# A change to a kernel

A Trainium2 kernel in raw Bass. Each change is traced through the code before it is run; then its result is given, and at the end why.

## The inputs

The reference program's inputs, by name, type and shape:

~~~text
x: float32 [8, 256, 256]
ctx_1024: float32 [8, 77, 256]
L0_xattn_sa_wq: float32 [256, 256]
L0_xattn_sa_bq: float32 [256]
L0_xattn_sa_wk: float32 [256, 256]
L0_xattn_sa_bk: float32 [256]
L0_xattn_sa_wv: float32 [256, 256]
L0_xattn_sa_bv: float32 [256]
L0_xattn_sa_wo: float32 [256, 256]
L0_xattn_sa_bo: float32 [256]
L0_xattn_ca_wq: float32 [256, 256]
L0_xattn_ca_bq: float32 [256]
L0_xattn_ca_wk: float32 [256, 256]
L0_xattn_ca_bk: float32 [256]
L0_xattn_ca_wv: float32 [256, 256]
L0_xattn_ca_bv: float32 [256]
L0_xattn_ca_wo: float32 [256, 256]
L0_xattn_ca_bo: float32 [256]
L0_xattn_ln1_g: float32 [256]
L0_xattn_ln1_b: float32 [256]
L0_xattn_ln2_g: float32 [256]
L0_xattn_ln2_b: float32 [256]
L0_xattn_ln3_g: float32 [256]
L0_xattn_ln3_b: float32 [256]
L0_xattn_router_w: float32 [256, 8]
L0_xattn_router_b: float32 [8]
L0_xattn_e_w1: float32 [8, 256, 1024]
L0_xattn_e_b1: float32 [8, 1024]
L0_xattn_e_w2: float32 [8, 1024, 256]
L0_xattn_e_b2: float32 [8, 256]
~~~

## The kernel

This version passes the check below. Parts that the changes do not touch are left out, as marked.

~~~python
from contextlib import ExitStack
import concourse.bass as bass
from concourse import mybir
ALU = mybir.AluOpType
ACT = mybir.ActivationFunctionType
AX = mybir.AxisListType.X
F32 = mybir.dt.float32
BF16 = mybir.dt.bfloat16
I32 = mybir.dt.int32
U32 = mybir.dt.uint32
P = 128
B, S, D = 8, 256, 256
H = 16
HD = D // H
SE = 77
E, FF, TOPK = 8, 1024, 2
T = B * S
QT_N = S // P
DC = D // P
FC = FF // P
HC = H // DC
STRIPS = 4
# ... lines 23 to 27 left out
NDUMMY = NBLK - T * TOPK // P
XS_ROWS = E * REGION + NDUMMY * P
Y_PAD = T * TOPK
Y_ROWS = Y_PAD + (E + NDUMMY) * P
# ... lines 32 to 37 stand in the diff
def a_unit(m):
    c, r = divmod(m, 6)
# ... lines 40 to 46 stand in the diff
    def __init__(self, n, at, had):
        self.bank, self.filled, self.had = n % 2, at(n + 1), had
class Unit:
    def __init__(self, what, n, pos, at, at_half, freed, after):
        self.kind, self.b, self.m = what
        self.bank, self.turn = pos % SB, n % 2
        self.done, self.turn_done, self.freed, self.after = at(n + 1), at_half(n // 2 + 1), freed, after
# ... lines 54 to 81 stand in the diff
        nonlocal bank_n, unit_n, o_had
        at_bank = lambda n: n if i is None else i * bank_step + n
        at_unit = lambda n: n if i is None else i * unit_step + n
        at_half = lambda n: n if i is None else i * (unit_step // 2) + n
        units, pos, upto = {}, 0, None
        for name, what in steps:
            if name == "scores":
                kind, b, m = what
                k = pos % SB
                units[what[0], m] = Unit(what, unit_n, pos, at_unit, at_half, None if s_had[k] is None else at_unit(s_had[k] + 1),
                                         o_had if m == 0 else None)
                s_had[k] = unit_n
                if m == 0:
                    o_had = (kind, b)
                unit_n, pos = unit_n + 1, pos + 1
                upto = at_unit(unit_n)
            if name in ("scores", "turn", "values"):
                yield name, units[what[0], what[2]], None
            elif name in no_bank:
                yield name, what, upto
            else:
# ... lines 103 to 106 left out
                yield name, what, w
    def batches(t):
        return [x if 0 <= x < B else None for x in (t + 1, t + 2, t, t - 1)]
    for t in range(-2, TURN0):
        yield from numbered(turn_steps(*batches(t)), None, 0, 0)
    steady = list(turn_steps(*batches(TURN0)))
    per_bank = sum(name not in no_bank | {"scores", "turn", "values"} for name, _ in steady)
    assert per_bank % 2 == 0 and unit_n % 2 == 0
    yield "enter", None, None
# ... lines 116 to 121 left out
    yield from numbered(turn_steps(t + 1, t + 2, t, t - 1), i, per_bank, UNITS)
    assert bank_n - bank_0 == per_bank and unit_n - unit_0 == UNITS
    assert s_0 == [n - unit_n for n in s_had] and had_0 == [name for name, _ in had]
    bank_n, unit_n = bank_0 + per_bank * NL, unit_0 + UNITS * NL
    s_had[:] = [n + UNITS * (NL - 1) for n in s_had]
    last = [(name, what) for name, what in turn_steps(*batches(TURN1 - 1)) if name not in no_bank | {"scores", "turn", "values"}][-2:]
# ... lines 128 to 132 left out
class Chain:
# ... lines 134 to 136 left out
        self.i, self.before = i, self.n
# ... lines 138 to 140 left out
    def link(self, ins):
        self.n += 1
        ins.then_inc(self.sem, 1)
        self.eng.wait_ge(self.sem, self.n if self.i is None else self.n + self.per * self.i)
def decoder_layer(nc, t, out):
    ctx = ExitStack()
    with ctx:
        def sb(name, shape, dt=F32):
            return ctx.enter_context(nc.sbuf_tensor(name, shape, dt))
        def sem(name):
            return ctx.enter_context(nc.semaphore(name))
        xs_dram = nc.dram_tensor("dispatched", (XS_ROWS, ROW), F32, kind="Internal").ap()
        y_dram = nc.dram_tensor("expert_rows", (Y_ROWS, D), F32, kind="Internal").ap()
        x2_dram = nc.dram_tensor("x2_rows", (T, D), F32, kind="Internal").ap()
        w1 = sb("w1", [P, DC, E, FF])
        w2 = sb("w2", [P, E, FC, D])
        kz = w2[:, E - 2:E, :, :]
# ... lines 158 to 160 left out
        def part(n):
            at[0] += n
            assert at[0] <= SHARED, at[0]
# ... lines 164 to 166 left out
        xres = part(QT_N * D).rearrange("p (t d) -> p t d", t=QT_N)
        qT = part(DC * S).rearrange("p (c n) -> p c n", c=DC)
        kT = part(DC * S).rearrange("p (c n) -> p c n", c=DC)
# ... lines 170 to 178 left out
        y_a = xres
# ... lines 180 to 183 left out
        bias_rows, b1_rows = w2[0:4 * DC, E - 1, 0, 0:P], w2[0:E * FC, E - 1, 1, 0:P]
        bias = sb("bias", [P, 4 * DC])
        b1 = sb("b1", [P, E * FC])
        xT = sb("xT", [P, DC, S])
        q2T = sb("q2T", [P, DC, S])
        x1 = sb("x1", [P, QT_N, D])
        x1res = sb("x1res", [P, QT_N, D])
        ctx_in = sb("ctx_in", [SE, D])
        cT = sb("cT", [P, DC, SE])
        k2T = sb("k2T", [P, DC, SE])
# ... lines 194 to 200 stand in the diff
        rT = sb("rT", [H, S])
        rexp = sb("rexp", [P, DC, S])
        oT = sb("oT", [P, DC, S])
        rows = sb("rows", [P, TOPK, QT_N, ROW])
        y_b = rows[:, 1, :, 0:D]
# ... lines 206 to 234 left out
        before = sb("before", [P, P], BF16)
        onesb = sb("onesb", [P, P], BF16)
        hmask = sb("hmask", [P, HC])
# ... lines 238 to 250 left out
        bank = [ctx.enter_context(nc.psum_tensor(f"bank{k}", [P, 512], F32)) for k in range(8)]
        s_bank, t_bank, w_bank, o_bank = bank[0:SB], bank[SB:5], bank[5:7], bank[7]
# ... lines 253 to 263 left out
        experts_loaded, late_loaded = sem("experts_loaded"), sem("late_loaded")
        x_loaded, ctx_loaded = sem("x_loaded"), sem("ctx_loaded")
        work_filled = sem("work_filled")
        xT_ready, xres_ready = sem("xT_ready"), sem("xres_ready")
        q_ready, kT_ready, kz_ready, vz_ready = sem("q_ready"), sem("kT_ready"), sem("kz_ready"), sem("vz_ready")
        cT_ready, k2T_ready, k2z_ready, v2z_ready = sem("cT_ready"), sem("k2T_ready"), sem("k2z_ready"), sem("v2z_ready")
        x1T_ready, q2_ready, x2T_ready = sem("x1T_ready"), sem("q2_ready"), sem("x2T_ready")
        scores_ready, max_ready, probs_ready = sem("scores_ready"), sem("max_ready"), sem("probs_ready")
        turned = sem("turned")
        probsT_ready = [sem(f"probsT_ready{k}") for k in range(2)]
        values_done = sem("values_done")
        rinv_ready, rT_ready, rexp_ready, oT_ready = ({k: sem(f"{n}{k}") for k in "AB"} for n in
                                                      ("rinv_ready", "rT_ready", "rexp_ready", "oT_ready"))
        var_ready, rstd_ready, z_ready = ({k: sem(f"{n}{k}") for k in "AB"} for n in
                                          ("var_ready", "rstd_ready", "z_ready"))
        x1_ready, x1res_ready, x2_ready, rows_ready = sem("x1_ready"), sem("x1res_ready"), sem("x2_ready"), sem("rows_ready")
# ... lines 280 to 299 left out
        tail_x = [w1_flat[:, 3 * G * s + 2 * G:3 * G * s + 3 * G].rearrange("p (t d) -> p t d", t=QT_N) for s in range(2)]
        taken = {"xT": xT_ready, "q": q_ready, "k": kT_ready, "v": vz_ready, "cT": cT_ready, "k2": k2T_ready, "v2": v2z_ready, "x1T": x1T_ready,
                 "q2": q2_ready, "x2T": x2T_ready, "route": logits_ready, "rank": places_ready}
        for k in "AB":
# ... lines 304 to 310 stand in the diff
                sp.dma_start(x_in, t["x"][bass.ds(b, 1), :, :].rearrange("a (t p) d -> p (a t) d", p=P)).then_inc(x_loaded, 16)
            def load_ctx(b):
                sp.dma_start(ctx_in[:, :], t["ctx"][bass.ds(b, 1), :, :].rearrange("a s d -> s (a d)")).then_inc(ctx_loaded, 16)
            load_x(0)
            for k in ("wq", "wk", "wv", "wo"):
                sp.dma_start(wA[k], t[f"sa_{k}"].rearrange("(k p) n -> p k n", p=P)).then_inc(wA_loaded, 16)
                if k == "wq":
                    for n, v in enumerate(("sa_bq", "sa_bk", "ca_bq", "ca_bk")):
                        sp.dma_start(w2[DC * n:DC * n + DC, E - 1, 0, 0:P], t[v].rearrange("(c p) -> c p", p=P)).then_inc(rows_loaded, 16)
                    sp.dma_start(b1_rows, t["e_b1"].rearrange("e (f p) -> (e f) p", p=P)).then_inc(rows_loaded, 16)
            for k, v in (("bvA", "sa_bv"), ("boA", "sa_bo"), ("g1", "ln1_g"), ("be1", "ln1_b"), ("bvB", "ca_bv"), ("boB", "ca_bo"),
                         ("g2", "ln2_g"), ("be2", "ln2_b"), ("g3", "ln3_g"), ("be3", "ln3_b")):
                sp.dma_start(vecs[k][:, :], t[v].rearrange("(a n) -> a n", a=1).to_broadcast([P, D])).then_inc(vec_loaded, 16)
            sp.dma_start(rb[:, :], t["router_b"].rearrange("(a n) -> a n", a=1).to_broadcast([P, E])).then_inc(vec_loaded, 16)
# ... lines 325 to 334 left out
            def store_x2(b):
                sp.wait_ge(x2_ready, b + 1)
                sp.dma_start(x2_dram[bass.ds(b * S, S), :].rearrange("(t p) d -> p t d", p=P), rows[:, 0, :, 0:D]).then_inc(x2_stored, 16)
            def next_x(b):
                sp.wait_ge(xT_ready, b)
                sp.wait_ge(xres_ready, b)
# ... lines 341 to 353 left out
            store_x2(NL - 1)
            next_ctx(B - 1)
            store_x2(NL)
            sp.wait_ge(rT_ready["A"], B)
# ... lines 358 to 363 stand in the diff
                r = sp.value_load(pad_row[0:1, e:e + 1], min_val=e * REGION, max_val=e * REGION + T)
                sp.dma_start(xs_dram[bass.ds(r, P), 0:D], filler[:, :]).then_inc(pads_written, 16)
                sp.dma_start(xs_dram[bass.ds(r, P), D:ROW], padmeta[:, e, :]).then_inc(pads_written, 16)
            sp.wait_ge(dummies_written, 16 * (NDUMMY + 1))
            sp.wait_ge(pads_written, 16 * 2 * E)
            sp.wait_ge(dispatched, 16 * QT_N * TOPK * B)
            def load_block(j, slot_):
# ... lines 371 to 373 left out
                sp.dma_start(b2b[slot_], t["e_b2"][bass.ds(e, 1), :].to_broadcast([P, D])).then_inc(blk_loaded[slot_], 16)
# ... lines 375 to 385 left out
            sp.wait_ge(x2_stored, 16 * B)
            def load_parts(g, s):
                for k in range(TOPK):
                    sp.dma_start(tail_y[s][:, k, :, :], y_dram[bass.ds(g * S + k * T, S), :].rearrange("(t p) d -> p t d", p=P)).then_inc(parts_loaded[s], 16)
                sp.dma_start(tail_x[s], x2_dram[bass.ds(g * S, S), :].rearrange("(t p) d -> p t d", p=P)).then_inc(parts_loaded[s], 16)
# ... lines 391 to 394 left out
            with sp.Fori(0, B // 2 - 1) as i:
# ... lines 396 to 400 left out
            for s in range(2):
                sp.wait_ge(tail_out, B - 2 + s + 1)
                store(B - 2 + s, s)
            for s in range(2):
                sp.wait_ge(out_written[s], 16 * (B // 2))
        @block.tensor
        def _(pe):
            def open_bank(w):
                if w.had is not None:
                    name, b = w.had
                    pe.wait_ge(taken[name], b + 1)
                return w_bank[w.bank]
            def turn4(w, src):
                o = open_bank(w)
                for c in range(DC):
                    for tt in range(QT_N):
                        last = nc.tensor.transpose(o[:, c * S + tt * P:c * S + tt * P + P], src[:, tt, c * P:c * P + P], ident[:, :])
                last.then_inc(work_filled, 1)
            def across(w, wt, src, n):
                o = open_bank(w)
                for c in range(DC):
                    for k in range(DC):
                        last = nc.tensor.matmul(o[:, c * n:c * n + n], wt[:, k, c * P:c * P + P], src[:, k, :], start=k == 0, stop=k == DC - 1)
                last.then_inc(work_filled, 1)
            def along(w, wt, src):
                o = open_bank(w)
                for tt in range(QT_N):
                    for k in range(DC):
                        last = nc.tensor.matmul(o[:, tt * D:tt * D + D], src[:, k, tt * P:tt * P + P], wt[:, k, :], start=k == 0, stop=k == DC - 1)
                last.then_inc(work_filled, 1)
            def scores(u):
                if u.freed is not None:
                    pe.wait_ge(probs_ready, u.freed)
                o = s_bank[u.bank]
                if u.kind == "A":
# ... lines 436 to 449 stand in the diff
                    nc.tensor.matmul(o[:, 0:4 * SE].rearrange("p (h k) -> p h k", h=4), q2T[:, c, q * P:q * P + P],
                                     k2z[:, c, heads[0]:heads[0] + 4, :], start=True, stop=True).then_inc(scores_ready, 1)
            def turn(u):
                pe.wait_ge(probs_ready, u.done)
                o, p = t_bank[u.turn], probs[u.bank]
                for j in range(4):
                    if u.kind == "A":
                        last = nc.tensor.transpose(o[:, j * P:j * P + P], p[:, j * P:j * P + P], ident[:, :])
                    else:
                        last = nc.tensor.transpose(o[0:SE, j * P:j * P + P], p[:, j * SE:j * SE + SE], ident[:, :])
# ... lines 460 to 466 stand in the diff
                        pe.wait_ge(oT_ready[u.after[0]], u.after[1] + 1)
                if u.kind == "A":
                    c, q, heads, keys = a_unit(u.m)
                    n = keys // P
                    for kt in range(n):
                        for a, s_ in enumerate(heads):
                            par, strip, h = s_ // STRIPS, s_ % STRIPS, head_of(c, s_)
                            last = nc.tensor.matmul(o_bank[32 * strip:32 * strip + 32, c * S + q * P:c * S + q * P + P],
# ... lines 475 to 481 stand in the diff
                                                v2z[:, 32 * h:32 * h + 32], p[0:SE, a * P:a * P + P], start=par == 0, stop=par == 1)
                last.then_inc(values_done, 1)
            def rows_of_rinv(w, k, b):
# ... lines 485 to 489 left out
            def spread_rinv(w, k, b):
                o = open_bank(w)
                pe.wait_ge(rT_ready[k], b + 1)
                for c in range(DC):
                    last = nc.tensor.matmul(o[:, c * S:c * S + S], spread[:, c, :], rT[:, :], start=True, stop=True)
# ... lines 495 to 498 left out
            nc.tensor.transpose(t_bank[0][:, 0:4 * DC], bias_rows, ident[0:4 * DC, 0:4 * DC])
            nc.tensor.transpose(t_bank[1][:, 0:E * FC], b1_rows, ident[0:E * FC, 0:E * FC]).then_inc(bias_turned, 1)
            scope = ExitStack()
            for name, what, w in batch_script(lambda: scope.enter_context(pe.Fori(0, NL))):
                if name == "leave":
                    scope.close()
                elif name == "xT":
                    pe.wait_ge(x_loaded, what * 16 + 16)
                    turn4(w, x_in)
                elif name in ("q", "k"):
# ... lines 509 to 511 left out
                    across(w, wA["w" + name], xT, S)
                elif name == "v":
                    along(w, wA["wv"], xT)
                elif name == "cT":
# ... lines 516 to 519 left out
                    for c in range(DC):
                        last = nc.tensor.transpose(o[:, c * SE:c * SE + SE], ctx_in[:, c * P:c * P + P], ident[0:SE, 0:SE])
                    last.then_inc(work_filled, 1)
                elif name == "k2":
# ... lines 524 to 556 left out
                elif name in ("woA", "woB"):
                    pe.wait_ge(oT_ready[name[-1]], what + 1)
# ... lines 559 to 599 left out
            def down(j, e):
# ... lines 601 to 604 left out
                for f in range(FC):
                    last = nc.tensor.matmul(y_bank[n % 2][:, 0:D], gT[:, f, :], w2[:, bass.ds(e, 1), f, :], start=f == 0, stop=f == FC - 1)
                last.then_inc(yb_filled, 1)
            def step(j, prev, nxt):
                turn_h(prev)
                e = load_e(j)
                up(j, 0, e)
                up(j, 1, e)
                if nxt is not None:
# ... lines 614 to 621 stand in the diff
            up(0, 1, e0)
            turn_x(1)
            turns = (NBLK - 2) // RING
            with pe.Fori(0, turns) as i:
# ... lines 626 to 628 left out
                step(j, j - 1, j + 1 if j + 1 < NBLK else None)
            turn_h(NBLK - 1)
            down(NBLK - 1, load_e(NBLK - 1))
        @block.scalar
# ... lines 633 to 639 stand in the diff
            nc.scalar.copy(b1[:, :], t_bank[1][:, 0:E * FC]).then_inc(bias_ready, 1)
            act.wait_ge(bias_ready, 1)
            def shifted(w, dst, n, col):
                act.wait_ge(work_filled, w.filled)
                for c in range(DC):
                    last = nc.scalar.activation(dst[:, c, :], w_bank[w.bank][:, c * n:c * n + n], ACT.Identity, bias=bias[:, col + c:col + c + 1])
# ... lines 646 to 648 left out
            for name, what, w in batch_script(lambda: scope.enter_context(act.Fori(0, NL))):
# ... lines 650 to 652 left out
                elif name in ("xT", "x1T", "x2T"):
                    ready = {"xT": xT_ready, "x1T": x1T_ready, "x2T": x2T_ready}[name]
                    act.wait_ge(work_filled, w.filled)
                    ins = nc.scalar.copy(flat(xT), w_bank[w.bank][:, :])
# ... lines 657 to 663 stand in the diff
                    act.wait_ge(work_filled, w.filled)
                    ins = nc.scalar.copy(flat(cT), w_bank[w.bank][:, 0:DC * SE])
                    ins.then_inc(cT_ready, 1)
                elif name == "k2":
                    if not (isinstance(b, int) and b == 0):
                        act.wait_ge(k2z_ready, b)
                    ins = shifted(w, k2T, SE, 3 * DC)
                    ins.then_inc(k2T_ready, 1)
                elif name in ("rTA", "rTB"):
                    act.wait_ge(work_filled, w.filled)
                    ins = nc.scalar.copy(rT[:, :], w_bank[w.bank][0:H, 0:S])
                    ins.then_inc(rT_ready[name[-1]], 1)
                elif name in ("RA", "RB"):
                    act.wait_ge(work_filled, w.filled)
                    ins = nc.scalar.copy(flat(rexp), w_bank[w.bank][:, :])
                    ins.then_inc(rexp_ready[name[-1]], 1)
                elif name == "scores":
# ... lines 681 to 706 stand in the diff
            def jv(j, add):
                return j + add if isinstance(j, int) else j[1] * RING + (j[2] + add)
            def take_x(j):
                act.wait_ge(xbT_filled, jv(j, 1))
                nc.scalar.copy(xbT.rearrange("p c n -> p (c n)"), x_bank[:, 0:D]).then_inc(xbT_ready, 1)
            def gelu(j):
                e = act.value_load(blk_e[0:1, bass.ds(jv(j, 0), 1)], min_val=0, max_val=E - 1)
                act.wait_ge(hT_filled, jv(j, 1))
                for f in range(FC):
                    last = nc.scalar.activation(gT[:, f, :], g_bank[f // 4][:, f % 4 * P:f % 4 * P + P], ACT.Gelu, bias=b1[:, bass.ds(e * FC + f, 1)])
# ... lines 717 to 730 left out
        def _(pool):
            own = Chain(pool, pool_own, POOL_LINKS, NL)
            gp = nc.gpsimd
            own.link(gp.memset(ident[:, :], 0.0))
            own.link(gp.affine_select(out=ident[:, :], in_=ident[:, :], compare_op=ALU.not_equal, fill=1.0, base=0, pattern=[[-1, P]], channel_multiplier=1))
            own.link(gp.memset(identb[:, :], 0.0))
            own.link(gp.affine_select(out=identb[:, :], in_=identb[:, :], compare_op=ALU.not_equal, fill=1.0, base=0, pattern=[[-1, P]], channel_multiplier=1))
            own.link(gp.memset(causal[:, :], 0.0))
            own.link(gp.affine_select(out=causal[:, :], in_=causal[:, :], compare_op=ALU.is_ge, fill=MASKED, base=0, pattern=[[-1, P]], channel_multiplier=1))
            own.link(gp.memset(before[:, :], 1.0))
            own.link(gp.affine_select(out=before[:, :], in_=before[:, :], compare_op=ALU.is_gt, fill=0.0, base=0, pattern=[[1, P]], channel_multiplier=-1))
            hm = hmask[:, :].rearrange("p (a s) -> p a s", a=2)
            own.link(gp.memset(hmask[:, :], 1.0))
            own.link(gp.affine_select(out=hm, in_=hm, compare_op=ALU.is_ge, fill=0.0, base=0, pattern=[[-HD, 2], [-2 * HD, STRIPS]], channel_multiplier=1))
            own.link(gp.affine_select(out=hm, in_=hm, compare_op=ALU.is_ge, fill=0.0, base=HD - 1, pattern=[[HD, 2], [2 * HD, STRIPS]], channel_multiplier=-1))
            own.link(gp.memset(spread[:, :, :], 1.0))
            own.link(gp.affine_select(out=spread[:, :, :], in_=spread[:, :, :], compare_op=ALU.is_ge, fill=0.0, base=0, pattern=[[P, DC], [1, P]], channel_multiplier=-HD))
            own.link(gp.affine_select(out=spread[:, :, :], in_=spread[:, :, :], compare_op=ALU.is_ge, fill=0.0, base=HD - 1, pattern=[[-P, DC], [-1, P]], channel_multiplier=HD))
            own.link(gp.iota(iota8[:, :], pattern=[[1, E]], base=0, channel_multiplier=0, allow_small_or_imprecise_dtypes=True))
            own.link(gp.iota(base[:, :], pattern=[[REGION, E]], base=0, channel_multiplier=0, allow_small_or_imprecise_dtypes=True))
            own.link(gp.iota(run[:, :], pattern=[[REGION, E]], base=0, channel_multiplier=0, allow_small_or_imprecise_dtypes=True))
            own.link(gp.iota(idf[:, :, :], pattern=[[T, TOPK], [P, QT_N]], base=0, channel_multiplier=1, allow_small_or_imprecise_dtypes=True))
            own.link(gp.iota(jgrid[:, :], pattern=[[1, NBLK]], base=0, channel_multiplier=0, allow_small_or_imprecise_dtypes=True))
            own.link(gp.memset(padmeta[:, :, :], 0.0))
            gp.iota(padmeta[:, :, 0:1].bitcast(I32), pattern=[[P, E + NDUMMY], [0, 1]], base=Y_PAD, channel_multiplier=1).then_inc(consts_pool, 1)
            def two(x):
                return x[:, None, :].to_broadcast([P, QT_N, D])
# ... lines 758 to 763 left out
            for name, what, w in batch_script(loop):
                b = what
                first = isinstance(b, int) and b == 0
                if name == "leave":
                    own.leave()
                    scope.close()
                elif name == "xres":
                    pool.wait_ge(x_loaded, b * 16 + 16)
# ... lines 772 to 786 stand in the diff
                elif name == "zA":
                    pool.wait_ge(z_ready["A"], b + 1)
                    own.link(gp.tensor_tensor(y_a, y_a, two(vecs["g1"]), ALU.mult))
                    gp.tensor_tensor(x1[:, :, :], y_a, two(vecs["be1"]), ALU.add).then_inc(x1_ready, 1)
                elif name == "x1res":
                    pool.wait_ge(x1_ready, b + 1)
                    if not first:
                        pool.wait_ge(sum_ready["B"], b)
                    gp.tensor_tensor(x1res[:, :, :], x1[:, :, :], two(vecs["boB"]), ALU.add).then_inc(x1res_ready, 1)
                elif name == "zB":
                    pool.wait_ge(z_ready["B"], b + 1)
                    own.link(gp.tensor_tensor(y_b, y_b, two(vecs["g2"]), ALU.mult))
                    if not first:
                        pool.wait_ge(dispatched, b * (16 * QT_N * TOPK))
                        pool.wait_ge(x2_stored, b * 16)
                    gp.tensor_tensor(rows[:, 0, :, 0:D], y_b, two(vecs["be2"]), ALU.add).then_inc(x2_ready, 1)
                    pool.wait_ge(x2_ready, b + 1)
                    gp.tensor_tensor(y_b, y_b, two(vecs["be2"]), ALU.add).then_inc(rows_ready, 1)
                elif name == "rank":
# ... lines 806 to 808 left out
                    for k in range(TOPK):
                        for tt in range(QT_N):
                            gp.indirect_dma_start(out=xs_dram, out_offset=bass.IndirectOffsetOnAxis(ap=slot[:, k, tt:tt + 1], axis=0),
                                                  in_=rows[:, k, tt, :], in_offset=None).then_inc(dispatched, 16)
            def put(j):
# ... lines 814 to 817 left out
                gp.indirect_dma_start(out=y_dram, out_offset=bass.IndirectOffsetOnAxis(ap=xb[s][:, D:D + 1].bitcast(U32), axis=0),
                                      in_=xb[s][:, 0:D], in_offset=None).then_inc(y_written[s], 16)
            turns = NBLK // RING
            with pool.Fori(0, turns) as i:
                for s in range(RING):
                    put(("loop", i, s))
            for j in range(turns * RING, NBLK):
                put(j)
            late = Chain(pool, pool_late, 2, B // 2)
            def finish(n, g, s):
                pool.wait_ge(tail_var, n)
                gp.tensor_tensor(rstd["A"][:, :], var["A"][:, :], half[:, :], ALU.pow).then_inc(tail_rstd, 1)
                pool.wait_ge(tail_z, n)
                late.link(gp.tensor_tensor(tail_x[s], tail_x[s], two(vecs["g3"]), ALU.mult))
                gp.tensor_tensor(tail_x[s], tail_x[s], two(vecs["be3"]), ALU.add).then_inc(tail_out, 1)
# ... lines 833 to 838 left out
        def _(dve):
# ... lines 840 to 850 left out
            def norm(k, y, res, resem, b, first, w):
                dve.wait_ge(work_filled, w.filled)
                dve.wait_ge(resem, b + 1)
                if k == "B" and not first:
                    dve.wait_ge(dispatched, b * (16 * QT_N * TOPK))
                ins = v.tensor_tensor(y, w_bank[w.bank][:, :].rearrange("p (t d) -> p t d", t=QT_N), res, ALU.add)
                ins.then_inc(sum_ready[k], 1)
                dve.wait_ge(sum_ready[k], b + 1)
                for tt in range(QT_N):
                    ins = v.bn_stats(stats[k][:, tt, :], y[:, tt, :])
                own.link(ins)
                dve.sem_inc(held["dve"], 1)
                for tt in range(QT_N):
                    ins = v.bn_aggr(mv[k][:, tt, :], stats[k][:, tt, :])
                own.link(ins)
                v.tensor_scalar(var[k][:, :], mv[k][:, :, 1], EPS, None, ALU.add).then_inc(var_ready[k], 1)
            def normalised(k, y, b):
                dve.wait_ge(rstd_ready[k], b + 1)
                for tt in range(QT_N):
                    ins = v.tensor_scalar(y[:, tt, :], y[:, tt, :], mv[k][:, tt, 0:1], rstd[k][:, tt:tt + 1], ALU.subtract, ALU.mult)
                ins.then_inc(z_ready[k], 1)
            def scaled_q(w, dst, col, ready):
                dve.wait_ge(work_filled, w.filled)
                for c in range(DC):
                    ins = v.tensor_scalar(dst[:, c, :], w_bank[w.bank][:, c * S:c * S + S], bias[:, col + c:col + c + 1], HD ** -0.5, ALU.add, ALU.mult)
                ins.then_inc(ready, 1)
            def spread_v(dst, src, bv, n):
                d4 = dst.rearrange("p (s a x) -> p s a x", s=H // 2, a=2)
                s4 = src.rearrange("p (s a x) -> p s a x", s=H // 2, a=2)
                b4 = bv[0:n, :].rearrange("p (s a x) -> p s a x", s=H // 2, a=2)
                for par in range(2):
                    ins = v.tensor_tensor(d4[:, :, par, par * HD:par * HD + HD], s4[:, :, par, :], b4[:, :, par, :], ALU.add)
# ... lines 883 to 888 left out
            for name, what, w in batch_script(loop):
                b = what
                first = isinstance(b, int) and b == 0
                if name == "leave":
                    own.leave()
                    scope.close()
                elif name == "q":
# ... lines 896 to 904 stand in the diff
                        ins = spread_v(vz[:, tt, :], w_bank[w.bank][:, tt * D:tt * D + D], vecs["bvA"], P)
                    ins.then_inc(vz_ready, 1)
                elif name == "v2":
                    dve.wait_ge(work_filled, w.filled)
                    ins = spread_v(v2z[:, :], w_bank[w.bank][0:SE, 0:D], vecs["bvB"], SE)
                    ins.then_inc(v2z_ready, 1)
# ... lines 911 to 936 stand in the diff
                    if not first:
                        dve.wait_ge(rT_ready[k], b)
                    v.reciprocal(rinv[k][:, :, :], sums[k][:, :, :]).then_inc(rinv_ready[k], 1)
                elif name in ("oTA", "oTB"):
                    k, upto = name[-1], w
# ... lines 942 to 953 stand in the diff
                    ins.then_inc(logits_ready, 1)
                    dve.wait_ge(logits_ready, b + 1)
                    dve.sem_inc(held["dve"], 1)
# ... lines 957 to 959 left out
                    v.tensor_scalar(ntop[:, :], top[:, :, 0], -1.0, None, ALU.mult).then_inc(rmax_ready, 1)
# ... lines 961 to 963 left out
                    own.link(v.tensor_copy(topf[:, :, :], topi[:, :, 0:TOPK]))
                    for k in range(TOPK):
                        for tt in range(QT_N):
# ... lines 967 to 972 stand in the diff
                    ins = v.tensor_tensor(pdif[:, :], pdif[:, :], erec[:, :], ALU.mult)
                    ins.then_inc(pdif_ready, 1)
                    dve.wait_ge(pexp_ready, b + 1)
                    own.link(v.tensor_scalar(den[:, :], pexp[:, :], 1.0, None, ALU.add))
                    own.link(v.reciprocal(cw[:, 0, :], den[:, :]))
                    own.link(v.tensor_tensor(cw[:, 1, :], pexp[:, :], cw[:, 0, :], ALU.mult))
                elif name == "rank":
                    dve.wait_ge(work_filled, w.filled)
                    o = w_bank[w.bank]
                    own.link(v.tensor_tensor(run1[:, :], run[:, :], o[:, 2 * E:3 * E], ALU.add))
                    v.tensor_tensor(place[:, 0, :], o[:, 0:E], run[:, :], ALU.add)
                    own.link(v.tensor_tensor(place[:, 1, :], o[:, E:2 * E], run1[:, :], ALU.add))
                    v.tensor_tensor(run[:, :], run1[:, :], o[:, 3 * E:4 * E], ALU.add).then_inc(places_ready, 1)
                    for k in range(TOPK):
                        for tt in range(QT_N):
                            own.link(v.tensor_tensor(picked[:, :], hot[k][:, tt, :], place[:, tt, :], ALU.mult))
                            own.link(v.tensor_reduce(slotf[:, k, tt:tt + 1], picked[:, :], AX, ALU.add))
                    if not first:
# ... lines 991 to 994 left out
                    v.tensor_scalar(idf[:, :, :], idf[:, :, :], float(S), None, ALU.add).then_inc(slots_ready, 1)
            own.link(v.tensor_copy(pad_row[:, :], run[:, :]))
            own.link(v.tensor_tensor(nb[:, :], run[:, :], base[:, :], ALU.subtract))
            own.link(v.tensor_scalar(nb[:, :], nb[:, :], float(P - 1), None, ALU.add))
# ... lines 999 to 1001 left out
            own.link(v.tensor_tensor_scan(cum[:, :], ones8[:, :], nb[:, :], 0.0, ALU.mult, ALU.add))
            wide = lambda x: x[:, None, :].to_broadcast([P, NBLK, E])
            own.link(v.tensor_tensor(ge, jgrid[:, :, None].to_broadcast([P, NBLK, E]), wide(cum), ALU.is_ge))
            own.link(v.tensor_reduce(blkf, ge, AX, ALU.add))
            own.link(v.tensor_tensor(ge, ge, wide(nb), ALU.mult))
            own.link(v.tensor_reduce(skipped, ge, AX, ALU.add))
            own.link(v.tensor_tensor(skipped, jgrid[:, :], skipped, ALU.subtract))
            own.link(v.tensor_scalar(skipped, skipped, float(P), None, ALU.mult))
            own.link(v.scalar_tensor_tensor(out=blk_row[:, :], in0=blkf, scalar=float(REGION), in1=skipped, op0=ALU.mult, op1=ALU.add))
            v.tensor_scalar(blk_e[:, :], blkf, float(E - 1), None, ALU.min).then_inc(tables_ready, 1)
            h_bank, y_bank = bank[0:2], bank[6:8]
            moe = Chain(dve, dve_moe, RING, (NBLK - 2) // RING)
            def jv(j, add):
# ... lines 1015 to 1022 left out
            def take_y(j):
# ... lines 1024 to 1026 left out
                moe.link(v.tensor_tensor(xb[s][:, 0:D], y_bank[n % 2][:, 0:D], b2b[s], ALU.add))
                v.tensor_scalar(xb[s][:, 0:D], xb[s][:, 0:D], xb[s][:, D + 1:D + 2], None, ALU.mult).then_inc(y_ready, 1)
# ... lines 1029 to 1040 left out
            tail = Chain(dve, dve_tail, 8, B // 2)
            def total(i, s):
                dve.wait_ge(parts_loaded[s], i * 48 + 48)
                x = tail_x[s]
                tail.link(v.tensor_tensor(tail_y[s][:, 0, :, :], tail_y[s][:, 0, :, :], tail_y[s][:, 1, :, :], ALU.add))
                tail.link(v.tensor_tensor(x, x, tail_y[s][:, 0, :, :], ALU.add))
                for tt in range(QT_N):
                    ins = v.bn_stats(stats["A"][:, tt, :], x[:, tt, :])
                tail.link(ins)
                dve.sem_inc(held["dve"], 1)
                for tt in range(QT_N):
                    ins = v.bn_aggr(mv["A"][:, tt, :], stats["A"][:, tt, :])
                tail.link(ins)
                ins = v.tensor_scalar(var["A"][:, :], mv["A"][:, :, 1], EPS, None, ALU.add)
                ins.then_inc(tail_var, 1)
                dve.wait_ge(tail_rstd, 2 * i + s + 1)
                for tt in range(QT_N):
                    ins = v.tensor_scalar(x[:, tt, :], x[:, tt, :], mv["A"][:, tt, 0:1], rstd["A"][:, tt:tt + 1], ALU.subtract, ALU.mult)
                ins.then_inc(tail_z, 1)
            with dve.Fori(0, B // 2) as i:
                tail.enter(i)
# ... lines 1062 to 1068 stand in the diff
          "ca_wo", "ca_bo", "ln1_g", "ln1_b", "ln2_g", "ln2_b", "ln3_g", "ln3_b", "router_w", "router_b", "e_w1", "e_b1", "e_w2", "e_b2"]
def kernel(**inputs):
    import numpy as np
    import concourse.bacc as bacc
    from concourse.bass_utils import run_bass_kernel_spmd
# ... lines 1074 to 1076 left out
    for short, name in names.items():
        a = np.ascontiguousarray(inputs[name])
        arrays[f"in_{short}"] = a
        aps[short] = nc.dram_tensor(f"in_{short}", a.shape, mybir.dt.from_np(a.dtype), kind="ExternalInput").ap()
    out = nc.dram_tensor("layer_out", (B, S, D), F32, kind="ExternalOutput").ap()
# ... lines 1082 to 1084 left out
~~~

## The check

Each version is built for the chip and then run in the instruction-level simulator with its race detector on. The run must end, and the outputs must be finite and agree with the reference within bounds. A version can fail by a data race, a semaphore race, a deadlock, NaN or inf, wrong values, a read of memory that it has not written, or a refusal by the build. The simulator fills memory that was never written with NaN and refuses most reads of bytes that still belong to an earlier tile. The race detector takes semaphore waits and drains, with what follows from them, as order. Queue order serves between TensorE's matmuls and transposes, except in the row-tile case below; on another engine it does not order a compute instruction's write after an earlier compute instruction's read, whatever the distance. It also counts as data races, when nothing orders them, two engines on one PSUM bank and 32-partition quadrant, reads included; two matmuls from different row tiles of one tiling mode into one bank and quadrant; and two Pool instructions in which different Q7 cores both read or both write the same 16 partitions, the cores being counted from each operand's start partition. A wait on an engine's compute instruction covers its earlier compute instructions. Most reads of SBUF or PSUM bytes last written under another tensor's name are refused, padding included.

## Change 1, to the kernel above

~~~diff
--- before.py
+++ after.py
@@ -32,6 +32,8 @@
 UA, UB = 12, 8
 UNITS = UA + UB
 SB = 3
+TB = 3
+LAG = 4
 TURN0, TURN1 = 1, B - 2
 NL = TURN1 - TURN0
 RING = 4
@@ -40,7 +42,7 @@
     return (c, 0, range(4 * r, 4 * r + 4), P) if r < 2 else (c, 1, range(2 * r - 4, 2 * r - 2), S)
 def b_unit(m):
     q, c, par = m // 4, m // 2 % 2, m % 2
-    return c, q, range(4 * par, 4 * par + 4)
+    return c, q, range(4 * par, 4 * par + 4), SE
 def head_of(c, slot):
     return c * HC + 2 * (slot % STRIPS) + slot // STRIPS
 class WorkUse:
@@ -54,28 +56,29 @@
 def turn_steps(a, f, b, p):
     def pipeline(units, hooks):
         n = len(units)
-        for k in range(n + 3 if n else max(hooks) + 1):
+        for k in range(n + LAG + 1 if n else max(hooks) + 1):
             if k < n:
                 yield ("scores", units[k])
             if 0 <= k - 2 < n:
                 yield ("turn", units[k - 2])
-            if 0 <= k - 3 < n:
-                yield ("values", units[k - 3])
+            if 0 <= k - LAG < n:
+                yield ("values", units[k - LAG])
             yield from hooks.get(k, ())
+        assert max(hooks) <= k
     def have(what, *names):
         return [(name, what) for name in names] if what is not None else []
     yield from pipeline([("A", a, m) for m in range(UA)] if a is not None else [],
-                        {1: have(p, "zB"), 5: have(p, "x2T"), 6: have(p, "route"), 10: have(p, "rank") + have(f, "xT"),
-                         12: have(f, "k"), 13: have(a, "rTA"), 14: have(f, "q") + have(a, "RA", "oTA")})
+                        {1: have(p, "zB"), 5: have(p, "x2T"), 6: have(p, "route"), 7: have(p, "gate"), 9: have(f, "xT"), 10: have(p, "rank"),
+                         12: have(f, "k"), 14: have(a, "rTA"), 15: have(f, "q"), 16: have(a, "RA", "oTA")})
     yield from have(f, "v") + have(a, "woA")
     if b is None:
-        yield from have(a, "zA") + have(f, "xres")
+        yield from have(a, "nA", "zA") + have(f, "xres")
     else:
-        yield from pipeline([("B", b, m) for m in range(UB)], {3: have(a, "zA") + have(f, "xres"), 9: have(b, "rTB")})
+        yield from pipeline([("B", b, m) for m in range(UB)], {1: have(a, "nA"), 4: have(a, "zA") + have(f, "xres"), 10: have(b, "rTB")})
     yield from have(a, "cT") + have(b, "RB") + have(a, "k2") + have(b, "oTB") + have(a, "v2")
-    yield from have(b, "woB") + have(a, "x1res", "x1T", "q2")
+    yield from have(b, "woB", "nB") + have(a, "x1res", "x1T", "q2")
 def batch_script(loop):
-    no_bank = {"zA", "zB", "oTA", "oTB", "xres", "x1res"}
+    no_bank = {"nA", "nB", "zA", "zB", "oTA", "oTB", "gate", "xres", "x1res"}
     bank_n, unit_n = 0, 0
     had, s_had, o_had = [None, None], [None] * SB, None
     def numbered(steps, i, bank_step, unit_step):
@@ -194,7 +197,7 @@
         k2z = sb("k2z", [P, DC, HC, SE])
         v2z = sb("v2z", [SE, H * 32])
         probs = [sb(f"probs{k}", [P, 512]) for k in range(SB)]
-        probsT = [sb(f"probsT{k}", [P, 512]) for k in range(2)]
+        probsT = [w2[:, E - 3, 2 * k:2 * k + 2, :].rearrange("p f d -> p (f d)") for k in range(TB)]
         nmax = [sb(f"nmax{k}", [P, 4]) for k in range(SB)]
         sums = {k: sb(f"sums{k}", [P, QT_N, H]) for k in "AB"}
         rinv = {k: sb(f"rinv{k}", [P, QT_N, H]) for k in "AB"}
@@ -304,7 +307,7 @@
             taken.update({"rT" + k: rT_ready[k], "R" + k: rexp_ready[k], "wo" + k: sum_ready[k]})
         block = ctx.enter_context(nc.Block())
         def turns_on(kind, m):
-            return "act" if kind == "B" or m % 3 == 2 else "dve"
+            return "act" if kind == "A" and len(a_unit(m)[2]) == 2 else "dve"
         @block.sync
         def _(sp):
             def load_x(b):
@@ -358,6 +361,8 @@
             for e in (E - 2, E - 1):
                 sp.dma_start(w2[:, e, :, :], t["e_w2"][e, :, :].rearrange("(f p) n -> p f n", p=P)).then_inc(late_loaded, 16)
             store_x2(B - 2)
+            sp.wait_ge(oT_ready["B"], B)
+            sp.dma_start(w2[:, E - 3, :, :], t["e_w2"][E - 3, :, :].rearrange("(f p) n -> p f n", p=P)).then_inc(late_loaded, 16)
             store_x2(B - 1)
             sp.wait_ge(tables_ready, 1)
             for e in range(E):
@@ -436,14 +441,14 @@
                     c, q, heads, keys = a_unit(u.m)
                     if u.m == 0:
                         pe.wait_ge(q_ready, u.b + 1)
-                        pe.wait_ge(kz_ready, 2 * (u.b + 1))
+                        pe.wait_ge(kz_ready, u.b + 1)
                     n = len(heads)
                     o3 = o[:, :].rearrange("p (h k) -> p h k", h=n)
                     nc.tensor.matmul(o3, qT[:, c, q * P:q * P + P], kz[:, c, heads[0]:heads[0] + n, 0:keys], start=True, stop=False)
                     nc.tensor.matmul(o3[:, :, keys - P:keys], identb[:, :], causal[:, None, :].to_broadcast([P, n, P]),
                                      start=False, stop=True).then_inc(scores_ready, 1)
                 else:
-                    c, q, heads = b_unit(u.m)
+                    c, q, heads, keys = b_unit(u.m)
                     if u.m == 0:
                         pe.wait_ge(q2_ready, u.b + 1)
                         pe.wait_ge(k2z_ready, u.b + 1)
@@ -460,7 +465,7 @@
                 last.then_inc(turned, 1)
             def values(u):
                 pe.wait_ge(probsT_ready[u.turn], u.turn_done)
-                p = probsT[u.turn]
+                p = probsT[u.bank]
                 if u.m == 0:
                     pe.wait_ge(vz_ready if u.kind == "A" else v2z_ready, u.b + 1)
                     if u.after is not None:
@@ -475,7 +480,7 @@
                                                     vz[:, kt, 32 * h:32 * h + 32], p[:, (a * n + kt) * P:(a * n + kt) * P + P],
                                                     start=par == 0 and kt == 0, stop=par == 1 and kt == n - 1)
                 else:
-                    c, q, heads = b_unit(u.m)
+                    c, q, heads, keys = b_unit(u.m)
                     for a, s_ in enumerate(heads):
                         par, strip, h = s_ // STRIPS, s_ % STRIPS, head_of(c, s_)
                         last = nc.tensor.matmul(o_bank[32 * strip:32 * strip + 32, c * S + q * P:c * S + q * P + P],
@@ -614,8 +619,8 @@
                     turn_x(nxt)
                 down(prev, load_e(prev))
             pe.wait_ge(tables_ready, 1)
-            pe.wait_ge(experts_loaded, 16 * (2 * E - 2))
-            pe.wait_ge(late_loaded, 16 * 2)
+            pe.wait_ge(experts_loaded, 16 * (2 * E - 3))
+            pe.wait_ge(late_loaded, 16 * 3)
             turn_x(0)
             e0 = load_e(0)
             up(0, 0, e0)
@@ -633,7 +638,7 @@
         def _(act):
             for e in range(E):
                 act.dma_start(w1[:, :, e, :], t["e_w1"][e, :, :].rearrange("(k p) n -> p k n", p=P)).then_inc(experts_loaded, 16)
-                if e < E - 2:
+                if e < E - 3:
                     act.dma_start(w2[:, e, :, :], t["e_w2"][e, :, :].rearrange("(f p) n -> p f n", p=P)).then_inc(experts_loaded, 16)
             act.wait_ge(bias_turned, 1)
             nc.scalar.copy(bias[:, :], t_bank[0][:, 0:4 * DC])
@@ -657,7 +662,7 @@
                     ins.then_inc(ready, 1)
                 elif name == "k":
                     if not (isinstance(b, int) and b == 0):
-                        act.wait_ge(kz_ready, 2 * b)
+                        act.wait_ge(kz_ready, b)
                     ins = shifted(w, kT, S, DC)
                     ins.then_inc(kT_ready, 1)
                 elif name == "cT":
@@ -681,26 +686,24 @@
                     u = what
                     act.wait_ge(max_ready, u.done)
                     p = probs[u.bank]
-                    if u.kind == "A":
-                        c, q, heads, keys = a_unit(u.m)
-                        for a, s_ in enumerate(heads):
-                            h = head_of(c, s_)
-                            last = nc.scalar.activation(p[:, a * keys:a * keys + keys], s_bank[u.bank][:, a * keys:a * keys + keys], ACT.Exp,
-                                                        bias=nmax[u.bank][:, a:a + 1], accum_out=sums["A"][:, q, h:h + 1])
-                        last.then_inc(probs_ready, 1)
-                    else:
-                        nc.scalar.activation(p[:, 0:4 * SE], p[:, 0:4 * SE], ACT.Exp).then_inc(probs_ready, 1)
+                    c, q, heads, keys = a_unit(u.m) if u.kind == "A" else b_unit(u.m)
+                    for a, s_ in enumerate(heads):
+                        h = head_of(c, s_)
+                        last = nc.scalar.activation(p[:, a * keys:a * keys + keys], s_bank[u.bank][:, a * keys:a * keys + keys], ACT.Exp,
+                                                    bias=nmax[u.bank][:, a:a + 1], accum_out=sums[u.kind][:, q, h:h + 1])
+                    last.then_inc(probs_ready, 1)
                 elif name == "turn":
                     u = what
                     if turns_on(u.kind, u.m) == "act":
                         act.wait_ge(turned, u.done)
                         n = P if u.kind == "A" else SE
-                        nc.scalar.copy(probsT[u.turn][0:n, :], t_bank[u.turn][0:n, :]).then_inc(probsT_ready[u.turn], 1)
+                        nc.scalar.copy(probsT[u.bank][0:n, :], t_bank[u.turn][0:n, :]).then_inc(probsT_ready[u.turn], 1)
                 elif name == "route":
                     act.wait_ge(rmax_ready, b + 1)
                     for tt in range(QT_N):
                         last = nc.scalar.activation(etop[:, tt, :], top[:, tt, :], ACT.Exp, bias=ntop[:, tt:tt + 1], accum_out=esum[:, tt:tt + 1])
                     last.then_inc(rexps_ready, 1)
+                elif name == "gate":
                     act.wait_ge(pdif_ready, b + 1)
                     nc.scalar.activation(pexp[:, :], pdif[:, :], ACT.Exp).then_inc(pexp_ready, 1)
             h_bank, g_bank, x_bank, y_bank = bank[0:2], bank[2:4], bank[4], bank[6:8]
@@ -772,15 +775,13 @@
                     if not first:
                         pool.wait_ge(x1_ready, b)
                     gp.tensor_tensor(xres, x_in, two(vecs["boA"]), ALU.add).then_inc(xres_ready, 1)
-                elif name == "k":
-                    pool.wait_ge(kT_ready, b + 1)
-                    gp.tensor_tensor(kz[:, 0, :, :], kT[:, 0, None, :].to_broadcast([P, HC, S]), hmask[:, :, None].to_broadcast([P, HC, S]), ALU.mult).then_inc(kz_ready, 1)
-                elif name == "k2":
-                    pool.wait_ge(k2T_ready, b + 1)
+                elif name in ("k", "k2"):
+                    src, dst, n, got, put = (kT, kz, S, kT_ready, kz_ready) if name == "k" else (k2T, k2z, SE, k2T_ready, k2z_ready)
+                    pool.wait_ge(got, b + 1)
                     for c in range(DC):
-                        last = gp.tensor_tensor(k2z[:, c, :, :], k2T[:, c, None, :].to_broadcast([P, HC, SE]), hmask[:, :, None].to_broadcast([P, HC, SE]), ALU.mult)
-                    last.then_inc(k2z_ready, 1)
-                elif name in ("woA", "woB"):
+                        last = gp.tensor_tensor(dst[:, c, :, :], src[:, c, None, :].to_broadcast([P, HC, n]), hmask[:, :, None].to_broadcast([P, HC, n]), ALU.mult)
+                    last.then_inc(put, 1)
+                elif name in ("nA", "nB"):
                     k = name[-1]
                     pool.wait_ge(var_ready[k], b + 1)
                     gp.tensor_tensor(rstd[k][:, :], var[k][:, :], half[:, :], ALU.pow).then_inc(rstd_ready[k], 1)
@@ -896,9 +897,6 @@
                     scaled_q(w, qT, 0, q_ready)
                 elif name == "q2":
                     scaled_q(w, q2T, 2 * DC, q2_ready)
-                elif name == "k":
-                    dve.wait_ge(kT_ready, b + 1)
-                    v.tensor_tensor(kz[:, 1, :, :], kT[:, 1, None, :].to_broadcast([P, HC, S]), hmask[:, :, None].to_broadcast([P, HC, S]), ALU.mult).then_inc(kz_ready, 1)
                 elif name == "v":
                     dve.wait_ge(work_filled, w.filled)
                     for tt in range(QT_N):
@@ -911,26 +909,15 @@
                 elif name == "scores":
                     u = what
                     dve.wait_ge(scores_ready, u.done)
-                    nm = nmax[u.bank]
-                    if u.kind == "A":
-                        c, q, heads, keys = a_unit(u.m)
-                        n = len(heads)
-                        v.tensor_reduce(nm[:, 0:n], s_bank[u.bank][:, :].rearrange("p (h k) -> p h k", h=n), AX, ALU.max, negate=True).then_inc(max_ready, 1)
-                    else:
-                        s3 = s_bank[u.bank][:, 0:4 * SE].rearrange("p (h k) -> p h k", h=4)
-                        own.link(v.tensor_reduce(nm[:, 0:4], s3, AX, ALU.max, negate=True))
-                        v.tensor_tensor(probs[u.bank][:, 0:4 * SE].rearrange("p (h k) -> p h k", h=4), s3,
-                                        nm[:, 0:4, None].to_broadcast([P, 4, SE]), ALU.add).then_inc(max_ready, 1)
+                    c, q, heads, keys = a_unit(u.m) if u.kind == "A" else b_unit(u.m)
+                    n = len(heads)
+                    v.tensor_reduce(nmax[u.bank][:, 0:n], s_bank[u.bank][:, 0:n * keys].rearrange("p (h k) -> p h k", h=n), AX, ALU.max, negate=True).then_inc(max_ready, 1)
                 elif name == "turn":
                     u = what
-                    if u.kind == "B":
-                        c, q, heads = b_unit(u.m)
-                        dve.wait_ge(probs_ready, u.done)
-                        lo = c * HC + heads[0] // STRIPS
-                        own.link(v.tensor_reduce(sums["B"][:, q, lo:c * HC + HC:2], probs[u.bank][:, 0:4 * SE].rearrange("p (h k) -> p h k", h=4), AX, ALU.add))
                     if turns_on(u.kind, u.m) == "dve":
                         dve.wait_ge(turned, u.done)
-                        v.tensor_copy(probsT[u.turn][:, :], t_bank[u.turn][:, :]).then_inc(probsT_ready[u.turn], 1)
+                        n = P if u.kind == "A" else SE
+                        v.tensor_copy(probsT[u.bank][0:n, :], t_bank[u.turn][0:n, :]).then_inc(probsT_ready[u.turn], 1)
                 elif name in ("rTA", "rTB"):
                     k = name[-1]
                     dve.wait_ge(probs_ready, w.upto)
@@ -942,12 +929,14 @@
                     dve.wait_ge(rexp_ready[k], b + 1)
                     dve.wait_ge(values_done, upto)
                     v.tensor_tensor(oT[:, :, :].rearrange("p c n -> p (c n)"), o_bank[:, :], rexp[:, :, :].rearrange("p c n -> p (c n)"), ALU.mult).then_inc(oT_ready[k], 1)
-                elif name == "woA":
-                    norm("A", y_a, xres, xres_ready, b, first, w)
+                elif name in ("woA", "woB"):
+                    w_norm = w
+                elif name == "nA":
+                    norm("A", y_a, xres, xres_ready, b, first, w_norm)
                 elif name in ("zA", "zB"):
                     normalised(name[-1], y_a if name == "zA" else y_b, b)
-                elif name == "woB":
-                    norm("B", y_b, x1res[:, :, :], x1res_ready, b, first, w)
+                elif name == "nB":
+                    norm("B", y_b, x1res[:, :, :], x1res_ready, b, first, w_norm)
                 elif name == "route":
                     dve.wait_ge(work_filled, w.filled)
                     ins = v.tensor_tensor(lg[:, :, :], w_bank[w.bank][:, 0:QT_N * E].rearrange("p (t e) -> p t e", t=QT_N), rb[:, None, :].to_broadcast([P, QT_N, E]), ALU.add)
@@ -967,6 +956,7 @@
                             ins = v.tensor_scalar(hot[k][:, tt, :], iota8[:, :], topf[:, tt, k:k + 1], None, ALU.is_equal)
                     own.link(ins)
                     v.tensor_tensor(member[:, :, :], hot[0][:, :, :], hot[1][:, :, :], ALU.add).then_inc(member_ready, 1)
+                elif name == "gate":
                     dve.wait_ge(rexps_ready, b + 1)
                     own.link(v.reciprocal(erec[:, :], esum[:, :]))
                     own.link(v.tensor_tensor(pdif[:, :], etop[:, :, 1], etop[:, :, 0], ALU.subtract))
@@ -1062,7 +1052,7 @@
                 for s in range(2):
                     total(i, s)
                 tail.leave()
-DVE_LINKS = 40
+DVE_LINKS = 24
 POOL_LINKS = 2
 _SHORT = {"ctx": "ctx_1024", "x": "x"}
 _LAYER = ["sa_wq", "sa_bq", "sa_wk", "sa_bk", "sa_wv", "sa_bv", "sa_wo", "sa_bo", "ca_wq", "ca_bq", "ca_wk", "ca_bk", "ca_wv", "ca_bv",
~~~

### Trace

1. Hunks in order.
 - Constants: `TB = 3`, `LAG = 4`.
 - `b_unit` returns a fourth value, SE.
 - `turn_steps`: values move from k-3 to k-LAG. Hooks move, and "gate", "nA" and "nB" are new and use no bank.
 - `probsT`: three views of `w2[:, E-3]`, no longer two own tensors.
 - `turns_on`: two-head A units go to ACT, all other units to DVE.
 - Sync: the w2 load of expert E-3 waits for `oT_ready["B"]` at B. The PE counts become 2E-3 and 3.
 - kz: Pool alone builds both halves, and the waits drop from 2(b+1) to b+1.
 - `values` and the copies index probsT by `u.bank`. `t_bank` and `probsT_ready` stay on `u.turn`.
 - ACT: B units run Exp from `s_bank` with a bias and `accum_out`. DVE's B subtraction and sums are removed.
 - DVE: norm moves to nA/nB through `w_norm`, gate is split from route, and `DVE_LINKS` goes from 40 to 24.

2. Space and bounds of probsT. `w2[:, E-3]` is FC × D = 8 × 256 floats. View k takes f = 2k..2k+1, which is 512 floats, so f = 0..5 are used and the shapes fit. kz takes E-2 and E-1, so the two are disjoint. The experts loop now loads w2 only for e < E-3 = 5, so no early load touches slice 5. The load of slice 5 waits for `oT_ready["B"]` >= 8. That product waited for `values_done` up to the last unit, so every probsT reader is finished. PE waits 16·3 on `late_loaded` (E-2, E-1 and E-3), and 8 + 5 = 13 = 2E-3 loads on the other semaphore. The counts agree.

3. Are all bytes of probsT that are read also written? For B, the copy writes rows 0:SE and values reads `p[0:SE, ...]`. For A, all 128 rows are written and read. The name stays w2 throughout. This closes.

4. Is probsT[bank] overwritten while values still reads it? Unit n uses pos % 3, and its predecessor in the slot is n-3. PE at step k issues scores(k), turn(k-2), values(k-4). So values(n-3) is issued at step n+1 and turn(n) at step n+2. The copy of n waits `turned >= done`, and that increment comes after values(n-3) on PE. The Trainium skill's TensorE page says matmuls complete in program order. The slot is safe within a pipeline. A new pipeline restarts pos at its own point, after all values of the earlier one.

5. Is t_bank[u.turn] overwritten while its copy still reads it? There are only two such banks: `t_bank = bank[SB:5]` = bank[3:5]. Unit n and unit n-2 share one. The writer is `turn(u)`, whose only wait is `pe.wait_ge(probs_ready, u.done)`. The reader of unit n-2 is `v.tensor_copy(probsT[...], t_bank[u.turn]...)` or ACT's copy, which increments `probsT_ready[u.turn]`. The only PE wait on that semaphore in the printed code is in `values`.
 - Before: values(n-2) was issued at step n-2+3 = n+1, one step before turn(n) at n+2. PE had therefore waited for the copy of n-2 before it transposed n.
 - After: values(n-2) is issued at step n-2+4 = n+2. In that step the code yields turn first and values second, so turn(n) is issued before that wait.

6. First trips by hand, batch t = -1: `batches(-1)` gives a = 0, f = 1, b = p = None.
 - PE step 2: scores(2), turn(0) into t_bank[0].
 - PE step 3: scores(3), waiting probs_ready 1; turn(1) into t_bank[1].
 - PE step 4: scores(4), waiting probs_ready 2; turn(2) into t_bank[0], waiting probs_ready 3; only then values(0), waiting `probsT_ready[0]` >= 1.
 The p hooks at 1, 5, 6 and 7 are empty and f starts with xT at 9, so no work-bank wait intervenes.

7. Does probs_ready 3 imply that the copy of unit 0 finished, by another chain? It comes from ACT's exp of unit 2, which waits for max_ready 3 from DVE. On DVE, step 2 is max(2) and then "turn" 0: `turns_on("A", 0)` is "dve", since that unit has four heads. So the copy of unit 0 comes after max(2) in DVE's queue and is not covered by its increment. On ACT the exp of unit 2 waits for nothing later. The first event covering the copy is max(3), hence exp(3), which is probs_ready 4; turn(2) does not wait for that. So DVE's read of t_bank[0] and PE's write of unit 2 into the same bank and quadrants are unordered.

8. Middle trip, n = 6: turn(6) waits for probs_ready of unit 6, whose max precedes copy(4) on DVE. For two-head units the copy runs on ACT after exp(n) in step n, and that is uncovered likewise. Loop trips and B units have the same pattern. Some hooks may add order at single steps, but not at the first.

9. Remaining places, briefly.
 - Exp writing probs[bank] for n against turn(n-3) reading it: exp(n) follows scores_ready(n), issued at step n, after turn(n-3) at n-1. Ordered.
 - nmax(n) against exp(n-3): scores(n) waits `freed`. Ordered.
 - B bounds: `s_bank[..., 0:4*77]` is 308 columns, all written by the scores matmul. PSUM read by ACT is legal.
 - kz: Pool writes after `kT_ready`, which follows the k fill at hook 12, after the last A scores at step 11. Ordered.
 - `w_norm`: woA sets it, and nA at B step 1 uses it before another wo step. The bank is held by `taken["woA"]` = sum_ready. Without b, nA follows at once.
 - DVE links removed: 8 B units × 2 = 16, and 40 - 16 = 24. Agrees.
 - gate: ACT's rexps in route, then DVE's pdif, then ACT's pexp, with pdif issued before DVE's wait for pexp. No cycle.
 - Hook maxima: A has 17 steps with max hook 16, B has 13 with max 10, so the assertion holds.

10. Weighing. Space, counts, liveness and the new Exp path close. The fault is the reuse of the two transposed-score banks: LAG 4 moved the only covering wait behind the next write. It occurs on every schedule as a missing order, from unit 2 of batch 0, and is also a PSUM bank conflict between PE and DVE. The forecast is a data race.

Verdict before the run: it fails with a data race (chance of passing: 4 in 100).

### Result

The version failed with a data race.

~~~text
PsumBankConflict: PSUM bank conflict (core 0): PE WRITE(bank3) and the earlier DVE READ(bank3) both use PSUM bank 3, partitions 0-31, and nothing orders them: the earlier instruction is DVE instruction #15 and engine PE is only synchronized with DVE instructions through #14.
Prior Instruction I-4642 : DVE TensorCopy wait:S[turned]>=1 out=[dt.float32@w2_set+10240:[[16384, 128], [1, 512]]] in=[dt.float32@bank3_set:[[512, 128], [1, 512]]]  update:S[probsT_ready0]++1
Current Instruction I-801 :  PE Matmult wait:S[probs_ready]>=3 out=[dt.float32@bank3_set:[[512, 128], [1, 128]]] in=[dt.float32@ident_set:[[128, 128], [1, 128]], dt.float32@probs2_set:[[512, 128], [1, 128]]] start_tensor_calc=True stop_tensor_calc=True is_transpose=True tile_size=(128, 128) tile_position=(0, 0) 
~~~

## Trying a fix

Steps 5 to 7 found this fault: I-801 is `turn` of unit 2, waiting only `probs_ready` >= 3, and DVE's I-4642 is the copy of unit 0 out of bank3. A repair must make `turn` wait for the copy of unit n-2, keeping LAG 4.

~~~diff
--- before.py
+++ after.py
@@ -54,4 +54,5 @@
         self.bank, self.turn = pos % SB, n % 2
         self.done, self.turn_done, self.freed, self.after = at(n + 1), at_half(n // 2 + 1), freed, after
+        self.turn_freed = None if n < 2 else at_half(n // 2)
 def turn_steps(a, f, b, p):
     def pipeline(units, hooks):
@@ -457,4 +458,6 @@
             def turn(u):
                 pe.wait_ge(probs_ready, u.done)
+                if u.turn_freed is not None:
+                    pe.wait_ge(probsT_ready[u.turn], u.turn_freed)
                 o, p = t_bank[u.turn], probs[u.bank]
                 for j in range(4):
~~~

Units of one parity before unit n number n // 2, so the new wait covers exactly the copy of n-2, by ACT or DVE, in loop trips too. That copy stands earlier in every queue's script, so no cycle arises. The increment for n may precede the wait in values(n-2), but it follows the increments which that wait counts, so no semaphore race. The remaining risk is a second fault hidden behind this early one. Chance of passing: 88 in 100.

The patched version passed the check.

The pass confirms that PE now orders each reuse of a `t_bank` behind the copy out of it, and that no second fault shows in the simulator; the patched version was not run on a chip. It cures the fault. `LAG = 4` stays, but each `turn(n)` waits for the copy of n-2, as before the change, so those two do not overlap. No other printed place needs mending.

## Why change 1 failed

Two engines on one PSUM bank and quadrant need an order between them, by the printed check and the Trainium skill's PSUM page. Before the change, the wait in `values(n-2)` at k-3 came one step ahead of `turn(n)` and protected these lines; with `LAG = 4` it falls in the same step, after `turn(n)`. That page measures collisions as error 1004 with wrong reads, and a late copy could also read the next unit's data, so a chip is exposed too (not run).

The trace in hindsight. The forecast before the run was right, and steps 5 to 7 decided it.

Step 8 is false in "max precedes copy(4) on DVE": `a_unit(4)` gives `range(4, 6)`, two heads, so `turns_on` puts that copy on ACT, after the Exp of unit 6. It is still uncovered. Its "B units have the same pattern" fails for the first two units of a pipeline, because the previous pipeline's values have all been waited for.

Step 4 is false in "A new pipeline restarts pos": `pos` is zeroed once per `numbered` call, and B continues from 12, bank 0. Its conclusion stands.

The patched version leaves the probsT, Exp and gate changes of steps 2 to 4 and 9 in place and passes, which settles those together for the simulator, though no run tested one alone.

To carry over. When a software pipeline's consumer stage is moved later, list every wait that stage carried and check whether an earlier-issued write relied on it to free its buffer, such as a PSUM bank; a deeper ring for the SBUF copies does not deepen the ring of banks.
